# A change to a kernel

A Trainium2 kernel in raw Bass. Each change is traced through the code before it is run; then its result is given, and at the end why.

## The inputs

From the reference program:

~~~python
kernel_name = 'mk_flamingo_gated_d1_seqx_r4_ee61b5'
~~~

The reference program's inputs, by name, type and shape:

~~~text
x: float32 [4, 512, 256]
ctx_1024: float32 [4, 512, 256]
g_xattn: float32 [1]
g_ffn: float32 [1]
L0_xattn_W_proj: float32 [256, 256]
L0_xattn_b_proj: float32 [256]
L0_ffn_Wg: float32 [8, 256]
L0_ffn_W1: float32 [8, 512, 256]
L0_ffn_W2: float32 [8, 512, 256]
L0_ffn_W3: float32 [8, 256, 512]
~~~

## The kernel

This version passes the check below. Parts that the changes do not touch are left out, as marked.

~~~python
from contextlib import ExitStack
import numpy as np
import concourse.bass as bass
from concourse import mybir
F32 = mybir.dt.float32
BF16 = mybir.dt.bfloat16
F16 = mybir.dt.float16
U32 = mybir.dt.uint32
I32 = mybir.dt.int32
ALU = mybir.AluOpType
ACT = mybir.ActivationFunctionType
AX = mybir.AxisListType
P = 128
B, T, D = 4, 512, 256
H, HD, WINDOW = 16, 16, 64
E, FI, TOPK = 8, 512, 2
NTOK = B * T
TPB = T // P
NT = NTOK // P
DB, FB = D // P, FI // P
EPS = 1e-5
Q_SCALE = 1.0 / HD ** 0.5
QUAD = 32
BAND = QUAD + 2 * WINDOW
PARTS = 6 * HD
ROWS = PARTS + 3
GROUP = 4
NG = H // GROUP
SLOTS_OF = (((0, 1, 2), (3, 5), (4,)), ((2, 3, 4), (1, 5), (0,)))
NEG = -1e30
REGION = NTOK + P
NTILES = NTOK * TOPK // P + E - 1
SPARE = E - 1
ROW = D + 2
CHUNK = DB * FI
NCHUNKS = 3 * E
STAGES = (0, 1, 2, 0, 1, 2, 0, 1, 3, 4, 5, 6, 2, 0, 1, 3)
def stage_of(i):
    n = i - E
    before = [m for m in range(n) if STAGES[m] == STAGES[n]]
    return STAGES[n], len(before) + 1, before[-1] + E if before else (E - 1 if STAGES[n] == 2 else None)
X_SCALE = 2.0 ** 11
SPLIT_ORDER = ([(0, e) for e in range(E)] + [(w, e) for w in (1, 2) for e in range(E // 2)] +
               [(w, e) for w in (1, 2) for e in range(E // 2, E)])
C_ID, C_MS, C_MT = 0, P, P + 3 * BAND
C_UP = C_MT + 2 * P
C_ONE = C_UP + P
NCB = C_ONE + P
C_IOTA, C_REG = NCB, NCB + E
C_TILE = C_REG + E
C_DEST = C_TILE + NTILES
C_P = C_DEST + NT
NCF = C_P + 1
SHEADS = [(0, 3), (3, 3), (6, 3), (9, 3), (12, 2), (14, 2)]
NS = len(SHEADS)
P_BUFS = 3
def constants():
    c = np.zeros((P, NCF), np.float32)
    p = np.arange(P)
    c[:, C_ID:C_ID + P] = np.eye(P)
    for kind in range(3):
        ms = c[:, C_MS + kind * BAND:C_MS + (kind + 1) * BAND]
        col = np.arange(BAND)[None, :]
        q = (p % QUAD)[:, None]
        ms[(col < q) | (col > q + 2 * WINDOW)] = NEG
        key = (p // QUAD * QUAD)[:, None] - WINDOW + col
        if kind == 0:
            ms[key < 0] = NEG
        if kind == 2:
            ms[key >= P] = NEG
    col = np.arange(2 * P)[None, :]
    mt = c[:, C_MT:C_MT + 2 * P]
    mt[(col < p[:, None]) | (col > p[:, None] + 2 * WINDOW)] = NEG
    c[:, C_UP:C_UP + P] = p[:, None] < p[None, :]
    c[:, C_ONE:C_ONE + P] = 1.0
    c[:, C_IOTA:C_IOTA + E] = np.arange(E)
    c[:, C_REG:C_REG + E] = np.arange(E) * REGION
    c[:, C_TILE:C_TILE + NTILES] = np.arange(NTILES)
    c[:, C_DEST:C_DEST + NT] = (np.arange(NT)[None, :] * P + p[:, None]).astype(np.int32).view(np.float32)
    c[:, C_P] = p
    pad = np.zeros((E + SPARE, P, ROW), np.float32)
    pad[:, :, D] = (NTOK + p[None, :]).astype(np.int32).view(np.float32)
    return c, pad
SCAN_UNIT = ((6, 7, 8, 9, 10, 11, 12, 13), (0, 1, 1, 2, 2, 3, 3, 4), (0, 1, 1, 2, 2, 3, 3, 4))
LOAD_UNIT = ((6, 7, 8, 9, 10, 11, 12, 13), (6, 7, 8, 9, 10, 11, 12, 13))
PREPARE = {2: ["ln1"], 3: ["xn"], 4: ["qturn"], 13: ["kpart1"], 14: ["ksplit", "qpart1"], 15: ["qsplit"]}
def prepare(b, names):
    made = {"kpart1": ("part1", b, 0), "ksplit": ("split", b, 0), "qpart1": ("part1", b, 1), "qsplit": ("split", b, 1)}
    return [made.get(name, (name, b)) for name in names]
def schedule():
    steps = [("ln1", 0), ("part1", 0, 0), ("split", 0, 0), ("stack", 0, 0), ("xn", 0), ("vcopy", 0), ("qturn", 0),
             ("part1", 0, 1), ("split", 0, 1), ("stack", 0, 1), ("ln1", 1), ("xn", 1)]
    between = {2: [("part1", 1, 0)], 6: [("split", 1, 0), ("stack", 1, 0), ("vcopy", 1)],
               10: [("qturn", 1), ("part1", 1, 1)], 13: [("split", 1, 1), ("stack", 1, 1)]}
    for u in range(NS * TPB):
        steps += [("smax", 0, u)] + between.get(u, [])
    steps += [("mrow", 0), ("mturn", 0)]
    splits = 0
    for b in range(B):
        first, last = (1, 10) if b == 0 else (5, 13)
        taken = 0
        for v in range(4 * NG):
# ... lines 103 to 128 left out
            if b + 1 < B and v == last - 1:
                steps.append(("mrow", b + 1))
            if b + 1 < B and v == last:
                steps.append(("mturn", b + 1))
            if b < B - 1:
                steps += [("wscan", E * b + e) for e in range(E) if SCAN_UNIT[b][e] == v]
                if b < B - 2:
                    steps += [("wload", E * (b + 1) + e) for e in range(E) if LOAD_UNIT[b][e] == v]
                if b == B - 2:
                    steps += {15: [("wpower",)]}.get(v, [])
            else:
                steps += {0: [("wturn",)], 1: [("wcast",)]}.get(v, [])
                if v >= 2:
                    steps.append(("whigh", splits))
                    splits += 1
            if b + 2 < B:
                steps += prepare(b + 2, PREPARE.get(v, []))
    steps.append(("pv", B - 1, 4 * NG - 1))
    steps.append(("yout", B - 1, NG - 1))
    b = B - 1
    highs, lows = iter(range(splits, NCHUNKS)), iter(range(splits - 1, NCHUNKS))
    last = [("yturn", b, NG - 1), "high", ("ynorm", b, NG - 1), ("pturn", b, 0), ("pturn", b, 1), "high", "low", "low",
            ("proj", b, 0), "high", "low", ("proj", b, 1), ("ln2", b), "high", "low", ("xn2", b), "high", "low", ("gturn", b, 0),
            ("gturn", b, 1), "high", ("gate", b, 0), ("gate", b, 1), ("top2", b, 0), ("gates", b, 0), ("rank", b, 0),
            "high", "low", ("scores2", b), ("top2", b, 1), ("gates", b, 1), ("rank", b, 1), ("send", b, 0),
            ("send", b, 1), ("table",)]
    for step in last:
        steps.append(("whigh", next(highs)) if step == "high" else ("wlow", next(lows)) if step == "low" else step)
    steps += [("whigh", i) for i in highs] + [("wlow", i) for i in lows]
    return steps
def routed(b, part):
    if b == B - 1:
        return TPB // 2 * part, TPB // 2 * (part + 1), b + part
    return 0, TPB, b
def post(b, v):
    steps = [[], [("yturn", b, NG - 1), ("ynorm", b, NG - 1)], [("pturn", b, 0)], [("proj", b, 0), ("pturn", b, 1)],
             [("proj", b, 1)], [("ln2", b)], [("xn2", b)], [("gturn", b, 0)], [("gate", b, 0)], [("gturn", b, 1)],
             [("gate", b, 1)], [("top2", b, 0)], [("rank", b, 0), ("gates", b, 0), ("send", b, 0)]]
    return steps[v] if v < len(steps) else []
def build(nc, x, ctx_in, ctx_t, g_xattn, g_ffn, wp, bp, wg, w1, w2, w3, cst, pad, ones, out, xs):
    steps = schedule()
    pm_use = {}
    for step in steps:
        if step[0] in ("wturn", "wcast", "mturn", "yturn", "pturn", "proj", "gturn", "gate", "rank"):
            pm_use[step] = len(pm_use) + 1
    with ExitStack() as stack:
        def sb(name, shape, dt=F32):
            return stack.enter_context(nc.sbuf_tensor(name, shape, dt))
        def bank(name, n=1):
            return stack.enter_context(nc.psum_tensor(name, [P, 512 * n], F32))
        def sem(name):
            return stack.enter_context(nc.semaphore(name))
        CF, CB = sb("CF", [P, NCF]), sb("CB", [P, NCB], BF16)
        X = sb("X", [P, NT, D])
        C = sb("C", [P, 2, TPB, D])
        VA = sb("VA", [P, 2, TPB, H, 2 * HD])
        XN = sb("XN", [P, TPB, DB, HD, H // DB])
        PART = sb("PART", [P, 2, 3, DB, T], BF16)
        RES = sb("RES", [P, DB, T])
        QS = sb("QS", [P, 2, H, T], BF16)
        KS = sb("KS", [P, 2, H, T], BF16)
        PR = sb("PR", [P, P_BUFS, GROUP, 2 * P])
        W1S = sb("W1S", [P, 1 + E, CHUNK])
        CT = W1S[:, 0, :].rearrange("p (b t) -> p b t", b=DB)
        WRAW = W1S[:, 1:1 + E, :]
        WP, WG, BT = sb("WP", [P, DB, D]), sb("WG", [P, DB, E]), sb("BT", [P, D])
        YS = sb("YS", [P, T])
        YN = sb("YN", [P, TPB, D])
        YR = sb("YR", [P, TPB, GROUP])
        TS = sb("TS", [P, 2, DB, P])
        XR = sb("XR", [P, TPB, TOPK, ROW])
        XRH = [XR[:, :, k, 0:D].bitcast(F16) for k in range(TOPK)]
# ... lines 201 to 203 left out
        VE, RS, HALF = sb("VE", [P, 2, TPB]), sb("RS", [P, B, TPB]), sb("HALF", [P, TPB])
        VE2, RS2 = sb("VE2", [P, TPB]), sb("RS2", [P, TPB])
        GT = sb("GT", [P, 2])
        TG = sb("TG", [P, 2])
        MX, MR = sb("MX", [P, 2, TPB, H]), sb("MR", [P, TPB, H])
        MS = sb("MS", [P, TPB, 3, H], BF16)
        MT = sb("MT", [3 * H, 2, T], BF16)
        SC = sb("SC", [P, TPB, E])
        M8, I8 = sb("M8", [P, TPB, 8]), sb("I8", [P, TPB, 8], U32)
        IDF = sb("IDF", [P, TPB, TOPK])
        OH = sb("OH", [P, TOPK, TPB, E])
        PICK = sb("PICK", [P, TPB, E])
        AB, AC = sb("AB", [P, TPB, E], BF16), sb("AC", [P, TPB + 1, E], BF16)
        DF = sb("DF", [P, TPB])
        EX = sb("EX", [P, TPB])
        G2 = sb("G2", [P, TPB, TOPK])
        SLOT, HIT = sb("SLOT", [P, TPB, E]), sb("HIT", [P, TPB, E])
        POSF, POS = sb("POSF", [P, TPB, TOPK]), sb("POS", [P, TPB, TOPK], U32)
        MXW, MW = sb("MXW", [P, 3, E]), sb("MW", [P, 3])
        WE = sb("WE", [P, 3], I32)
        EM, DG = sb("EM", [3, 1]), sb("DG", [3, 3])
        WE2 = sb("WE2", [P, 3])
        UP = sb("UP", [P, 3], I32)
        DOWN = sb("DOWN", [P, 3])
        IDH = sb("IDH", [P, P], F16)
        PPOS = sb("PPOS", [1, E], I32)
        CNT, TIL, END = sb("CNT", [P, E]), sb("TIL", [P, E], I32), sb("END", [P, E])
        TILF, ONE8 = sb("TILF", [P, E]), sb("ONE8", [P, E])
        PAST, BEF = sb("PAST", [1, NTILES, E]), sb("BEF", [1, NTILES, E])
        TE, TB, TR = sb("TE", [1, NTILES]), sb("TB", [1, NTILES]), sb("TR", [1, NTILES])
        TX = sb("TX", [1, 2, NTILES], I32)
        XG = sb("XG", [P, NTILES, 2])
        WF = [W1S[:, :, :].rearrange("p e i -> p (e i)").bitcast(F16),
              KS[:, :, :, :].rearrange("p a h t -> p (a h t)").bitcast(F16),
              QS[:, :, :, :].rearrange("p a h t -> p (a h t)").bitcast(F16)]
        arena = VA[:, :, :, :, :].rearrange("p a t h c -> p (a t h c)")
        STAGE = [C[:, 0, :, :].rearrange("p t d -> p (t d)"), C[:, 1, :, :].rearrange("p t d -> p (t d)"),
                 W1S[:, E, :]] + [arena[:, CHUNK * i:CHUNK * (i + 1)] for i in range(4)]
        SIL = arena[:, 0:2 * FI].rearrange("p (n i) -> p n i", n=2)
        HS = arena[:, 2 * FI:4 * FI].rearrange("p (n i) -> p n i", n=2)
        HH = arena[:, 4 * FI:8 * FI].bitcast(F16).rearrange("p (n s i) -> p n s i", n=4, s=2)
        arena2 = PR[:, :, :, :].rearrange("p a h t -> p (a h t)")
        XT = arena2[:, 0:4 * D].bitcast(F16).rearrange("p (n s b t) -> p n s b t", n=4, s=2, b=DB)
        YO = arena2[:, 4 * D:8 * D].rearrange("p (n d) -> p n d", n=4)
        HT = [half.bitcast(F16).rearrange("p (n s b t) -> p n s b t", n=2, s=2, b=FB)[:, i]
              for half in (W1S[:, E, :], arena2[:, 8 * D:12 * D]) for i in range(2)]
        PAD = PART[:, :, :, :, :].rearrange("p s n b t -> p (s n b t)").bitcast(F32)[:, 0:E * ROW].rearrange(
            "p (e r) -> p e r", e=E)
        PT = [bank("PT0"), bank("PT1")]
        PS = [bank("PS0"), bank("PS1")]
        PK = [bank("PK0"), bank("PK1")]
        PY = bank("PY")
        PM = bank("PM")
# ... lines 257 to 265 left out
        def bank_of(step):
            return tail.get(step, PM)
        def ts_of(step):
            return tail_ts[step[2]] if step in tail else TS
        P1, P2 = [PT[0], PS[0]], [PT[1], PS[1]]
        PYO = [PY, PM]
# ... lines 272 to 296 left out
        w_raw_in = [sem(f"w_raw_in{e}") for e in range(E)]
        stage_in = [sem(f"stage_in{i}") for i in range(max(STAGES) + 1)]
        w_scanned, w_power, em_ready, scales_ready, w_high, w_low = (sem(n) for n in (
            "w_scanned", "w_power", "em_ready", "scales_ready", "w_high", "w_low"))
        gates_ready = sem("gates_ready")
        xhigh_ready, xlow_ready = sem("xhigh_ready"), sem("xlow_ready")
        table_ready, tile_admitted = sem("table_ready"), sem("tile_admitted")
        xt_in = [sem(f"xt_in{i}") for i in range(4)]
        xg_in = [sem(f"xg_in{i}") for i in range(8)]
        ht_in = [sem(f"ht_in{i}") for i in range(4)]
        f_h1, f_sil, f_h2, f_hs, f_high, f_low, f_y, f_yo = (sem(n) for n in (
            "f_h1", "f_sil", "f_h2", "f_hs", "f_high", "f_low", "f_y", "f_yo"))
        x_out, f_added = sem("x_out"), sem("f_added")
        ident = CF[:, C_ID:C_ID + P]
        ident_b = CB[:, C_ID:C_ID + P]
        block = stack.enter_context(nc.Block())
        def raw(i):
            w, e = SPLIT_ORDER[i]
            return WRAW[:, e, :] if w == 0 else STAGE[stage_of(i)[0]]
        def keys_of(t, j):
            lo = P * t + QUAD * j - WINDOW
            return max(0, -lo), min(BAND, T - lo), lo
        def queries_of(kt):
            lo, hi = max(0, P * kt - WINDOW), min(T, P * kt + P + WINDOW)
            return lo, hi, lo - (P * kt - WINDOW)
        def pad_rows(queue, experts):
            queue.wait_ge(pad_in, 16)
            queue.wait_ge(ends_ready, 1)
            for e in experts:
                row = queue.value_load(PPOS[0:1, e:e + 1], min_val=e * REGION, max_val=e * REGION + NTOK)
                queue.dma_start(xs[bass.ds(row, P), :], PAD[:, e, :]).then_inc(spare_out, 16)
        @block.sync
        def _(sp):
            sp.dma_start(X[:, 0:TPB, :], x[0:T, :].rearrange("(t p) d -> p t d", p=P)).then_inc(x_in[0], 16)
            sp.dma_start(CT[:, :, :], ctx_t[:, :, 0:T]).then_inc(ct_in[0], 16)
            sp.dma_start(CF[:, :], cst[:, :]).then_inc(const_in, 16)
            sp.dma_start(C[:, 0, :, :], ctx_in[0:T, :].rearrange("(t p) d -> p t d", p=P)).then_inc(ctx_in_ready[0], 16)
            sp.dma_start(KS[PARTS:ROWS, :, :, :].rearrange("p a h t -> p (a h t)").bitcast(I32), ones
# ... lines 335 to 338 left out
            for step in steps:
# ... lines 340 to 344 left out
                elif step[0] == "wturn":
                    for side in range(2):
                        sp.wait_ge(stack_in[side], 96 * B)
                    sp.dma_start(PAD[:, :, :], pad[0:E].rearrange("e p r -> p e r")).then_inc(pad_in, 16)
                elif step[0] == "whigh":
                    i = step[1]
# ... lines 351 to 356 left out
                    if before is not None:
                        sp.wait_ge(w_low, before + 1)
                    elif stage >= 3:
                        sp.wait_ge(pv_done, 16 * B)
# ... lines 361 to 390 left out
                elif step[0] == "mturn":
# ... lines 392 to 396 left out
                    if b == 0:
                        for e in range(E):
                            sp.dma_start(WRAW[:, e], w2[:, e].rearrange("p b i -> p (b i)")).then_inc(w_raw_in[e], 16)
                        sp.dma_start(xs[E * REGION:E * REGION + SPARE * P, :],
                                     pad[E:E + SPARE].rearrange("e p r -> (e p) r")).then_inc(spare_out, 16)
                    if b + 2 < B:
                        sp.wait_ge(v_ready, b + 1)
                        sp.dma_start(C[:, b % 2, :, :], ctx_in[(b + 2) * T:(b + 3) * T, :].rearrange(
                            "(t p) d -> p t d", p=P)).then_inc(ctx_in_ready[b + 2], 16)
            pad_rows(sp, range(E // 2))
            sp.wait_ge(table_ready, 1)
            sp.wait_ge(sent, 16 * NT * TOPK)
            sp.wait_ge(spare_out, 16 * (1 + E))
            def row_of(j):
                return sp.value_load(TX[0:1, 0, j:j + 1], min_val=0, max_val=(E * REGION + (SPARE - 1) * P))
            def load(j, row):
                sp.dma_start_transpose(XT[:, j % 4, :, :, :].rearrange("p s b t -> p (s b) t"),
                                       xs[bass.ds(row, P), 0:D].bitcast(F16)).then_inc(xt_in[j % 4], 16)
            def turn_h(j):
                if j >= 4:
                    sp.wait_ge(f_y, j - 3)
                sp.wait_ge(f_low, j + 1)
                sp.dma_start_transpose(HT[j % 4][:, :, :, :].rearrange("p s b t -> p (s b) t"),
                                       HH[:, j % 4, :, :].rearrange("p s i -> p (s i)")).then_inc(ht_in[j % 4], 16)
            for j in range(4):
                load(j, row_of(j))
            for j in range(NTILES):
                row = row_of(j + 4) if j + 4 < NTILES else None
                turn_h(j)
                if row is not None:
                    load(j + 4, row)
            sp.wait_ge(x_out, 16 * B)
            sp.wait_ge(f_added, 16 * NTILES)
        @block.gpsimd
        def _(pool):
            done = [0]
            def chain(ins):
                done[0] += 1
                ins.then_inc(pool_step, 1)
                pool.wait_ge(pool_step, done[0])
            pool.memset(HALF[:, :], -0.5).then_inc(setup_done, 1)
            pool.memset(AC[:, 0, :], 0.0).then_inc(setup_done, 1)
            pool.memset(ONE8[:, :], 1.0).then_inc(setup_done, 1)
            pool.wait_ge(setup_done, 3)
            for step in steps:
                kind = step[0]
                if kind == "ln1":
                    b = step[1]
                    pool.wait_ge(var_ready, b + 1)
                    pool.tensor_tensor(RS[:, b, :], VE[:, b % 2, :], HALF[:, :], ALU.pow).then_inc(rstd_ready, 1)
                elif kind == "vcopy":
                    b = step[1]
                    if b == 0:
                        pool.memset(VA[:, :, :, :, HD:2 * HD], 1.0).then_inc(setup_done, 1)
                    pool.wait_ge(ctx_in_ready[b], 16)
                    if b >= 2:
                        pool.wait_ge(pv_done, 16 * (b - 1))
                    pool.tensor_copy(VA[:, b % 2, :, :, 0:HD], C[:, b % 2, :, :].rearrange(
                        "p t (h c) -> p t h c", h=H)).then_inc(v_ready, 1)
                elif kind == "qturn":
                    b = step[1]
                    pool.wait_ge(xn_ready, 4 * (b + 1))
                    pool.wait_ge(bias_done, 1)
                    xt = X[:, 4 * b:4 * b + 4, :]
                    pool.tensor_tensor(xt, xt, BT[:, :].unsqueeze(1).to_broadcast([P, TPB, D]),
                                       ALU.add).then_inc(x_biased, 1)
                elif kind == "ln2":
                    b = step[1]
                    pool.wait_ge(var2_ready, b + 1)
                    pool.tensor_tensor(RS2[:, :], VE2[:, :], HALF[:, :], ALU.pow).then_inc(rstd2_ready, 1)
                    pool.dma_start(out[b * T:(b + 1) * T, :].rearrange("(t p) d -> p t d", p=P),
                                   X[:, TPB * b:TPB * (b + 1), :]).then_inc(x_out, 16)
                elif kind == "gturn" and step[2] == 1:
                    b = step[1]
                    pool.wait_ge(xlow_ready, b + 1)
                    pool.tensor_copy(XRH[1][:, :, D:2 * D], XRH[0][:, :, D:2 * D]).then_inc(rows_copied, 1)
                elif kind == "send":
                    b = step[1]
                    t0, t1, n = routed(*step[1:])
                    pool.wait_ge(pos_ready, n + 1)
                    pool.wait_ge(gates_ready, n + 1)
                    pool.wait_ge(rows_copied, b + 1)
                    for t in range(t0, t1):
                        for k in range(TOPK):
                            pool.indirect_dma_start(
                                xs[:, :], bass.IndirectOffsetOnAxis(POS[:, t, k:k + 1], 0),
                                XR[:, t, k, :], None).then_inc(sent, 16)
            def scatter(j):
                pool.wait_ge(f_yo, j + 1)
                if j:
                    pool.wait_ge(f_added, 16 * j)
                pool.sem_inc(tile_admitted, 1)
                pool.indirect_dma_start(out[:, :], bass.IndirectOffsetOnAxis(XG[:, j, 0:1].bitcast(U32), 0),
                                        YO[:, j % 4, :], None, compute_op=ALU.add).then_inc(f_added, 16)
            pool.wait_ge(x_out, 16 * B)
            for j in range(NTILES):
                scatter(j)
        @block.scalar
        def _(act):
            for step in steps:
                kind = step[0]
                if kind in ("pturn", "gturn") and step[1] < B - 2:
                    act.wait_ge(pm_full, pm_use[step])
                    nc.scalar.activation(TS[:, :, :, :], PM[:, :].rearrange("p (t b q) -> p t b q", t=2, b=DB),
                                         ACT.Copy).then_inc(pm_free, 1)
                if kind == "part1":
# ... lines 503 to 528 left out
                elif kind == "yout":
                    b, g = step[1:]
                    act.wait_ge(pv_done, 16 * b + 4 * g + 4)
                    if b + g > 0:
                        before = 4 * b + g - 1
                        act.wait_ge(pm_free, pm_use["yturn", before // NG, before % NG])
                    nc.scalar.activation(YS[:, :], PY[:, :], ACT.Copy).then_inc(y_out, 1)
                elif kind == "gturn":
                    b, k = step[1:]
# ... lines 538 to 560 left out
            def beside(j):
                row = act.value_load(TX[0:1, 0, j:j + 1], min_val=0, max_val=(E * REGION + (SPARE - 1) * P))
                act.dma_start(XG[:, j, :], xs[bass.ds(row, P), D:D + 2]).then_inc(xg_in[j % 8], 16)
            def silu(j):
                act.wait_ge(f_h1, j + 1)
                nc.scalar.activation(SIL[:, j % 2, :], P1[j % 2][:, :], ACT.Silu, scale=DOWN[:, 0:1]).then_inc(f_sil, 1)
            def high(j):
                act.wait_ge(f_hs, j + 1)
                if j >= 4:
                    act.wait_ge(ht_in[j % 4], 16 * (j // 4))
                nc.scalar.activation(HH[:, j % 4, 0, :], HS[:, j % 2, :], ACT.Copy).then_inc(f_high, 1)
            act.wait_ge(table_ready, 1)
            act.wait_ge(sent, 16 * NT * TOPK)
            act.wait_ge(spare_out, 16 * (1 + E))
            for j in range(4):
# ... lines 576 to 584 left out
        def _(dve):
            done = [0]
            use = [0]
            def chain(ins):
                done[0] += 1
                ins.then_inc(dve_step, 1)
                dve.wait_ge(dve_step, done[0])
            def pm_used():
                use[0] += 1
                dve.wait_ge(pm_full, pm_use[("yturn",) + step[1:] if step[0] == "ynorm" else step])
            def table():
                chain(nc.vector.tensor_scalar(TIL[:, :], CNT[:, :], 1.0 / P, (P - 1) / P - (P - 1) / (2 * P),
                                              ALU.mult, ALU.add))
                chain(nc.vector.tensor_copy(TILF[:, :], TIL[:, :]))
                chain(nc.vector.tensor_tensor_scan(END[:, :], ONE8[:, :], TILF[:, :], 0.0, ALU.mult, ALU.add))
                chain(nc.vector.tensor_tensor(
                    PAST[:, :, :], CF[0:1, C_TILE:C_TILE + NTILES].unsqueeze(2).to_broadcast([1, NTILES, E]),
                    END[0:1, :].unsqueeze(1).to_broadcast([1, NTILES, E]), ALU.is_ge))
                chain(nc.vector.tensor_reduce(TE[:, :], PAST[:, :, :], AX.X, ALU.add))
                chain(nc.vector.tensor_tensor(BEF[:, :, :], PAST[:, :, :],
                                              TILF[0:1, :].unsqueeze(1).to_broadcast([1, NTILES, E]), ALU.mult))
                chain(nc.vector.tensor_reduce(TB[:, :], BEF[:, :, :], AX.X, ALU.add))
                chain(nc.vector.tensor_tensor(TB[:, :], CF[0:1, C_TILE:C_TILE + NTILES], TB[:, :], ALU.subtract))
                chain(nc.vector.tensor_scalar(TB[:, :], TB[:, :], float(P), None, ALU.mult))
                chain(nc.vector.scalar_tensor_tensor(out=TR[:, :], in0=TE[:, :], scalar=float(REGION), in1=TB[:, :],
                                                     op0=ALU.mult, op1=ALU.add))
                chain(nc.vector.tensor_copy(TX[:, 0, :], TR[:, :]))
                nc.vector.tensor_scalar(TX[:, 1, :], TE[:, :], float(E - 1), None, ALU.min).then_inc(table_ready, 1)
            for step in steps:
                kind = step[0]
                if kind == "ln1":
                    b = step[1]
                    dve.wait_ge(x_in[b], 16)
                    for t in range(TPB):
                        last = nc.vector.bn_stats(ST1[:, t, :], X[:, 4 * b + t, :])
# ... lines 620 to 622 left out
                    chain(last)
                    nc.vector.tensor_scalar(VE[:, b % 2, :], MV[:, b, :, 1], EPS, None, ALU.add).then_inc(var_ready, 1)
                elif kind == "xn":
                    b = step[1]
# ... lines 627 to 630 left out
                    for t in range(TPB):
                        nc.vector.tensor_scalar(
                            XN[:, t, :, :, :], X[:, 4 * b + t, :].rearrange("p (h b c) -> p b c h", b=DB, h=H // DB),
                            MV[:, b, t, 0:1], RS[:, b, t:t + 1], ALU.subtract, ALU.mult).then_inc(xn_ready, 1)
                    if b == 0:
                        dve.wait_ge(const_in, 16)
                        nc.vector.tensor_copy(CB[:, :], CF[:, 0:NCB]).then_inc(cb_ready, 1)
                        nc.vector.tensor_copy(IDH[:, :], ident).then_inc(cb_ready, 1)
                elif kind == "split":
# ... lines 640 to 653 left out
                    if (b, side) == (0, 1):
                        dve.wait_ge(tanh_done, 1)
                        nc.vector.tensor_scalar(BT[:, :], BT[:, :], TG[:, 0:1], None, ALU.mult).then_inc(bias_done, 1)
                elif kind == "smax":
                    b, t, u = step[1], step[2] // NS, step[2] % NS
# ... lines 659 to 661 left out
                    nc.vector.tensor_reduce(
                        MX[:, b % 2, t, h0:h0 + nh],
                        PS[i % 2][:, 0:nh * BAND].rearrange("p (h c) -> p h c", h=nh),
                        AX.X, ALU.max).then_inc(max_taken, 1)
                elif kind == "mrow":
                    b = step[1]
# ... lines 668 to 682 left out
                elif kind == "ynorm":
# ... lines 684 to 687 left out
                    nc.vector.tensor_tensor(
                        YN[:, :, g * 64:(g + 1) * 64].rearrange("p t (h c) -> p t h c", h=GROUP),
                        y[:, :, :, 0:HD], YR[:, :, :].unsqueeze(3).to_broadcast([P, TPB, GROUP, HD]),
                        ALU.mult).then_inc(pm_free, 1)
                elif kind in ("pturn", "gturn") and step[1] < B - 2:
                    use[0] += 1
# ... lines 694 to 697 left out
                elif kind == "proj":
# ... lines 699 to 701 left out
                    nc.vector.scalar_tensor_tensor(
                        out=X[:, i:i + 2, :], in0=bank_of(step)[:, :].rearrange("p (t d) -> p t d", t=2), scalar=TG[:, 0:1],
                        in1=X[:, i:i + 2, :], op0=ALU.mult, op1=ALU.add).then_inc(pm_free, 1)
                    dve.wait_ge(pm_free, use[0])
                elif kind == "ln2":
# ... lines 707 to 712 left out
                    chain(last)
                    nc.vector.tensor_scalar(VE2[:, :], MV2[:, :, 1], EPS, None, ALU.add).then_inc(var2_ready, 1)
                elif kind == "xn2":
                    b = step[1]
# ... lines 717 to 720 left out
                    for t in range(TPB):
                        nc.vector.tensor_scalar(XN2[:, t, :], X[:, 4 * b + t, :], MV2[:, t, 0:1],
                                                RS2[:, t:t + 1], ALU.subtract, ALU.mult).then_inc(xn2_ready, 1)
                elif kind == "wscan":
                    i = step[1]
                    dve.wait_ge(w_raw_in[i % E], 16 * (i // E + 1))
                    nc.vector.tensor_reduce(MXW[:, (i // E + 1) % 3, i % E:i % E + 1], WRAW[:, i % E], AX.X, ALU.max,
                                            apply_absolute_value=True).then_inc(w_scanned, 1)
                elif kind == "wpower":
                    dve.wait_ge(w_scanned, NCHUNKS)
                    chain(nc.vector.tensor_reduce(MW[:, :], MXW[:, :, :], AX.X, ALU.max))
                    chain(nc.vector.tensor_scalar(MW[:, :], MW[:, :], 2.0 ** -30, None, ALU.max))
                    nc.vector.tensor_scalar(WE[:, :], MW[:, :].bitcast(I32), 0x7F800000, None,
                                            ALU.bitwise_and).then_inc(w_power, 1)
                elif kind == "wturn":
                    pm_used()
                    nc.vector.tensor_reduce(EM[:, :], PM[0:3, 0:P], AX.X, ALU.max).then_inc(pm_free, 1)
                    dve.wait_ge(pm_free, use[0])
                    nc.vector.tensor_scalar(DG[:, :], CF[0:3, C_ID:C_ID + 3], EM[:, 0:1], None,
                                            ALU.mult).then_inc(em_ready, 1)
                elif kind == "wcast":
                    pm_used()
# ... lines 743 to 750 left out
                    nc.vector.tensor_scalar(DOWN[:, 2:3], DOWN[:, 2:3], WE2[:, 0:1], 2.0 ** -27 * D * D,
                                            ALU.mult, ALU.mult).then_inc(scales_ready, 1)
                elif kind == "wlow":
                    i = step[1]
# ... lines 755 to 757 left out
                    nc.vector.scalar_tensor_tensor(
                        out=WF[w][:, at + CHUNK:at + 2 * CHUNK], in0=raw(i),
                        scalar=UP[:, w:w + 1].bitcast(F32), in1=WF[w][:, at:at + CHUNK],
                        op0=ALU.mult, op1=ALU.subtract).then_inc(w_low, 1)
                elif kind == "table":
                    table()
                elif step == ("gate", B - 1, 1):
                    pass
                elif kind in ("gate", "scores2"):
# ... lines 767 to 769 left out
                    if half == 0:
                        dve.wait_ge(xhigh_ready, 2 * b + 1)
                        nc.vector.scalar_tensor_tensor(
                            out=XRH[0][:, :, D:2 * D], in0=XN2, scalar=X_SCALE, in1=XRH[0][:, :, 0:D],
                            op0=ALU.mult, op1=ALU.subtract).then_inc(xlow_ready, 1)
                    pm_used()
                    nc.vector.tensor_copy(SC[:, 2 * half:2 * half + 2, :],
# ... lines 777 to 821 left out
                elif kind == "rank":
# ... lines 823 to 827 left out
                    if b == B - 1 and t1 == TPB:
                        chain(nc.vector.tensor_copy(CNT[:, :], bank_[:, nt * E:nt * E + E]))
                        nc.vector.tensor_tensor(PPOS[:, :], CNT[0:1, :], CF[0:1, C_REG:C_REG + E],
                                                ALU.add).then_inc(ends_ready, 1)
                    nc.vector.tensor_tensor(SLOT[:, t0:t1, :], bank_[:, 0:nt * E].rearrange("p (t e) -> p t e", t=nt),
                                            reg, ALU.add).then_inc(pm_free, 1)
                    dve.wait_ge(pm_free, use[0])
                    for k in range(TOPK):
                        chain(nc.vector.tensor_tensor(HIT[:, t0:t1, :], OH[:, k, t0:t1, :], SLOT[:, t0:t1, :], ALU.mult))
                        chain(nc.vector.tensor_reduce(POSF[:, t0:t1, k], HIT[:, t0:t1, :], AX.X, ALU.add))
                    if b >= 1:
                        dve.wait_ge(sent, 16 * TOPK * TPB * b)
                    nc.vector.tensor_copy(POS[:, t0:t1, :], POSF[:, t0:t1, :]).then_inc(pos_ready, 1)
            def product(j):
                dve.wait_ge(f_sil, j + 1)
                dve.wait_ge(f_h2, j + 1)
                nc.vector.scalar_tensor_tensor(out=HS[:, j % 2, :], in0=P2[j % 2][:, :], scalar=DOWN[:, 1:2],
                                               in1=SIL[:, j % 2, :], op0=ALU.mult, op1=ALU.mult).then_inc(f_hs, 1)
                dve.wait_ge(f_high, j + 1)
                nc.vector.tensor_tensor(HH[:, j % 4, 1, :], HS[:, j % 2, :], HH[:, j % 4, 0, :],
                                        ALU.subtract).then_inc(f_low, 1)
            def gated(j):
                dve.wait_ge(xg_in[j % 8], 16 * (j // 8 + 1))
                if j >= 4:
                    dve.wait_ge(f_added, 16 * (j - 3))
                dve.wait_ge(f_y, j + 1)
                nc.vector.tensor_scalar(YO[:, j % 4, :], PYO[j % 2][:, 0:D], XG[:, j, 1:2], DOWN[:, 2:3],
                                        ALU.mult, ALU.mult).then_inc(f_yo, 1)
            for j in range(NTILES + 3):
                if j < NTILES:
                    product(j)
                if j >= 3:
                    gated(j - 3)
        @block.tensor
        def _(pe):
            use, last_use = [0], [0]
            def pm_take():
                if last_use[0]:
                    pe.wait_ge(pm_free, last_use[0])
                use[0] += 1
                last_use[0] = use[0]
            def keep_warm(n):
                for _ in range(n):
                    nc.tensor.matmul(PY[:, :], ident_b, CB[:, 0:512], start=True, stop=True)
            pe.wait_ge(const_in, 16)
            for step in steps:
                kind = step[0]
                if kind == "qturn":
                    b = step[1]
                    if b:
                        pe.wait_ge(parts_ready[1], 2 * b - 1)
                    for t in range(TPB):
                        pe.wait_ge(xn_ready, 4 * b + t + 1)
                        for blk in range(DB):
                            last = nc.tensor.transpose(PT[blk][:, t * P:(t + 1) * P],
                                                       XN[:, t, blk, :, :].rearrange("p c h -> p (c h)"), ident)
                        last.then_inc(q_turned, 1)
                elif kind == "smax":
                    b, t, u = step[1], step[2] // NS, step[2] % NS
                    if step == ("smax", 0, 0):
                        pe.wait_ge(cb_ready, 1)
                        keep_warm(10)
                        pe.wait_ge(parts_ready[1], 2)
                        keep_warm(22)
# ... lines 892 to 925 left out
                elif kind == "wturn":
                    pe.wait_ge(w_power, 1)
                    pm_take()
                    nc.tensor.transpose(PM[0:3, 0:P], WE[:, :].bitcast(F32), ident).then_inc(pm_full, 1)
                elif kind == "wcast":
                    pe.wait_ge(em_ready, 1)
                    pm_take()
                    nc.tensor.matmul(PM[:, 0:3], CF[0:3, C_ONE:C_ONE + P], DG[:, :], start=True,
                                     stop=True).then_inc(pm_full, 1)
                elif kind == "score":
                    b, v, pair = step[1:]
# ... lines 937 to 979 left out
                elif kind in ("pturn", "gturn"):
                    b, half = step[1:]
                    if kind == "pturn":
                        pe.wait_ge(pm_free, pm_use["yturn", b, NG - 1])
                    elif b == B - 1:
                        pe.wait_ge(xn2_ready, 4 * b + 2 * half + 2)
# ... lines 986 to 1012 left out
                elif kind == "rank":
                    t0, t1, before = routed(*step[1:])
                    bank_, n = bank_of(step), (t1 - t0) * E
                    pe.wait_ge(sel_ready, before + 1)
                    if step in tail:
                        use[0] += 1
# ... lines 1019 to 1026 left out
                    nc.tensor.matmul(bank_[:, n:n + E], CB[:, C_ONE:C_ONE + P], AC[:, t1, :],
                                     start=False, stop=True, skip_group_check=True).then_inc(pm_full, 1)
            def expert(j):
                return pe.value_load(TX[0:1, 1, bass.ds(j, 1)], min_val=0, max_val=E - 1)
            def products(bank_, turned, blocks, w, e, n, done):
                pairs = [(blk, s, t) for blk in range(blocks) for s, t in ((0, 0), (0, 1), (1, 0))]
                for i, (blk, s, t) in enumerate(pairs):
                    last = nc.tensor.matmul(bank_[:, 0:n], turned[:, s, blk, :],
                                            WF[w][:, bass.ds(e * (2 * CHUNK) + t * CHUNK + blk * n, n)],
                                            start=(i == 0), stop=(i == len(pairs) - 1))
                last.then_inc(done, 1)
            def hidden(j, r, e):
                pe.wait_ge(xt_in[r % 4], 4 * (j - r % 4) + 16)
                products(P1[r % 2], XT[:, r % 4], DB, 0, e, FI, f_h1)
                products(P2[r % 2], XT[:, r % 4], DB, 1, e, FI, f_h2)
            def outputs(j, r, e):
                pe.wait_ge(ht_in[r % 4], 4 * (j - r % 4) + 16)
                products(PYO[r % 2], HT[r % 4], FB, 2, e, D, f_y)
            pe.wait_ge(pm_free, use[0])
            pe.wait_ge(cb_ready, 2)
            pe.wait_ge(table_ready, 1)
            pe.wait_ge(sent, 16 * NT * TOPK)
            keep_warm(8)
            pe.wait_ge(w_low, NCHUNKS)
            first = [expert(j) for j in range(3)]
            hidden(0, 0, first[0])
            hidden(1, 1, first[1])
            pe.wait_ge(f_hs, 1)
            hidden(2, 2, first[2])
            def steady(j, r, again=True):
                e_next, e = expert(j + 3), expert(j)
                pe.wait_ge(f_hs, j + 2)
                hidden(j + 3, r + 3, e_next)
                if again:
                    pe.wait_ge(f_yo, j - 1)
                outputs(j, r, e)
# ... lines 1063 to 1074 left out
_OUT = (B, T, D)
def kernel(**inputs):
# ... lines 1077 to 1079 left out
    def rows(w, blocks):
        w = np.swapaxes(w, -1, -2)
        w = w.reshape(*w.shape[:-2], blocks, P, w.shape[-1])
        return np.ascontiguousarray(np.moveaxis(w, -2, 0))
    cst, pad = constants()
    arrays = {
        "x": np.ascontiguousarray(a["x"].reshape(NTOK, D)),
        "ctx_in": np.ascontiguousarray(a["ctx_1024"].reshape(NTOK, D)),
        "ctx_t": np.ascontiguousarray(a["ctx_1024"].reshape(NTOK, H // DB, DB, HD).transpose(3, 1, 2, 0).reshape(
            P, DB, NTOK)),
        "g_xattn": np.ascontiguousarray(a["g_xattn"]),
        "g_ffn": np.ascontiguousarray(a["g_ffn"]),
        "wp": rows(a["L0_xattn_W_proj"], DB),
        "bp": np.ascontiguousarray(a["L0_xattn_b_proj"]),
        "wg": rows(a["L0_ffn_Wg"], DB),
        "w1": rows(a["L0_ffn_W1"], DB),
        "w2": rows(a["L0_ffn_W2"], DB),
        "w3": rows(a["L0_ffn_W3"], FB),
        "cst": cst,
        "pad": pad,
        "ones": np.full((3, B // 2 * H * T // 2), 0x3F803F80, np.int32),
    }
    nc = _bacc.Bacc("TRN2", target_bir_lowering=False, num_devices=1)
    args = {k: nc.dram_tensor(k, v.shape, mybir.dt.from_np(v.dtype), kind="ExternalInput").ap()
            for k, v in arrays.items()}
    out = nc.dram_tensor("out", (NTOK + P, D), F32, kind="ExternalOutput").ap()
    xs = nc.dram_tensor("xs", (E * REGION + SPARE * P, ROW), F32, kind="Internal").ap()
    build(nc, out=out, xs=xs, **args)
    r = _run(nc, [arrays], core_ids=[0])
    return r.results[0]["out"][:NTOK].reshape(_OUT)
~~~

## The check

Each version is built for the chip and then run in the instruction-level simulator with its race detector on. The run must end, and the outputs must be finite and agree with the reference within bounds. A version can fail by a data race, a semaphore race, a deadlock, NaN or inf, wrong values, a read of memory that it has not written, or a refusal by the build. The simulator fills memory that was never written with NaN and refuses most reads of bytes that still belong to an earlier tile.

## Change 1, to the kernel above

~~~diff
--- before.py
+++ after.py
@@ -49,7 +49,8 @@
 C_IOTA, C_REG = NCB, NCB + E
 C_TILE = C_REG + E
 C_DEST = C_TILE + NTILES
-C_P = C_DEST + NT
+C_HALF = C_DEST + NT
+C_P = C_HALF + NTILES
 NCF = C_P + 1
 SHEADS = [(0, 3), (3, 3), (6, 3), (9, 3), (12, 2), (14, 2)]
 NS = len(SHEADS)
@@ -77,6 +78,7 @@
     c[:, C_REG:C_REG + E] = np.arange(E) * REGION
     c[:, C_TILE:C_TILE + NTILES] = np.arange(NTILES)
     c[:, C_DEST:C_DEST + NT] = (np.arange(NT)[None, :] * P + p[:, None]).astype(np.int32).view(np.float32)
+    c[:, C_HALF:C_HALF + NTILES] = np.arange(NTILES) % 2 * 0.5 - 0.25
     c[:, C_P] = p
     pad = np.zeros((E + SPARE, P, ROW), np.float32)
     pad[:, :, D] = (NTOK + p[None, :]).astype(np.int32).view(np.float32)
@@ -138,7 +140,7 @@
                     steps += {15: [("wpower",)]}.get(v, [])
             else:
                 steps += {0: [("wturn",)], 1: [("wcast",)]}.get(v, [])
-                if v >= 2:
+                if 2 <= v < 4 * NG - 1:
                     steps.append(("whigh", splits))
                     splits += 1
             if b + 2 < B:
@@ -146,8 +148,8 @@
     steps.append(("pv", B - 1, 4 * NG - 1))
     steps.append(("yout", B - 1, NG - 1))
     b = B - 1
-    highs, lows = iter(range(splits, NCHUNKS)), iter(range(splits - 1, NCHUNKS))
-    last = [("yturn", b, NG - 1), "high", ("ynorm", b, NG - 1), ("pturn", b, 0), ("pturn", b, 1), "high", "low", "low",
+    highs, lows = iter(range(splits, NCHUNKS)), iter(range(splits, NCHUNKS))
+    last = ["high", ("yturn", b, NG - 1), "high", ("ynorm", b, NG - 1), ("pturn", b, 0), ("pturn", b, 1), "high", "low", "low",
             ("proj", b, 0), "high", "low", ("proj", b, 1), ("ln2", b), "high", "low", ("xn2", b), "high", "low", ("gturn", b, 0),
             ("gturn", b, 1), "high", ("gate", b, 0), ("gate", b, 1), ("top2", b, 0), ("gates", b, 0), ("rank", b, 0),
             "high", "low", ("scores2", b), ("top2", b, 1), ("gates", b, 1), ("rank", b, 1), ("send", b, 0),
@@ -231,7 +233,7 @@
         TILF, ONE8 = sb("TILF", [P, E]), sb("ONE8", [P, E])
         PAST, BEF = sb("PAST", [1, NTILES, E]), sb("BEF", [1, NTILES, E])
         TE, TB, TR = sb("TE", [1, NTILES]), sb("TB", [1, NTILES]), sb("TR", [1, NTILES])
-        TX = sb("TX", [1, 2, NTILES], I32)
+        TX, TN = sb("TX", [1, 3, NTILES], I32), sb("TN", [1, NTILES], I32)
         XG = sb("XG", [P, NTILES, 2])
         WF = [W1S[:, :, :].rearrange("p e i -> p (e i)").bitcast(F16),
               KS[:, :, :, :].rearrange("p a h t -> p (a h t)").bitcast(F16),
@@ -306,7 +308,8 @@
         ht_in = [sem(f"ht_in{i}") for i in range(4)]
         f_h1, f_sil, f_h2, f_hs, f_high, f_low, f_y, f_yo = (sem(n) for n in (
             "f_h1", "f_sil", "f_h2", "f_hs", "f_high", "f_low", "f_y", "f_yo"))
-        x_out, f_added = sem("x_out"), sem("f_added")
+        x_out = sem("x_out")
+        f_added = [sem("f_added0"), sem("f_added1")]
         ident = CF[:, C_ID:C_ID + P]
         ident_b = CB[:, C_ID:C_ID + P]
         block = stack.enter_context(nc.Block())
@@ -426,7 +429,8 @@
                 if row is not None:
                     load(j + 4, row)
             sp.wait_ge(x_out, 16 * B)
-            sp.wait_ge(f_added, 16 * NTILES)
+            for r in range(2):
+                sp.wait_ge(f_added[r], 16 * ((NTILES + 1 - r) // 2))
         @block.gpsimd
         def _(pool):
             done = [0]
@@ -482,12 +486,16 @@
                                 xs[:, :], bass.IndirectOffsetOnAxis(POS[:, t, k:k + 1], 0),
                                 XR[:, t, k, :], None).then_inc(sent, 16)
             def scatter(j):
+                before = pool.value_load(TX[0:1, 2, j:j + 1], min_val=16, max_val=16 * NTILES) if j else None
                 pool.wait_ge(f_yo, j + 1)
+                if j >= 2:
+                    pool.wait_ge(f_added[j % 2], 16 * (j // 2))
                 if j:
-                    pool.wait_ge(f_added, 16 * j)
+                    pool.wait_ge(f_added[(j + 1) % 2], before)
                 pool.sem_inc(tile_admitted, 1)
                 pool.indirect_dma_start(out[:, :], bass.IndirectOffsetOnAxis(XG[:, j, 0:1].bitcast(U32), 0),
-                                        YO[:, j % 4, :], None, compute_op=ALU.add).then_inc(f_added, 16)
+                                        YO[:, j % 4, :], None, compute_op=ALU.add).then_inc(f_added[j % 2], 16)
+            pool.wait_ge(table_ready, 1)
             pool.wait_ge(x_out, 16 * B)
             for j in range(NTILES):
                 scatter(j)
@@ -604,6 +612,9 @@
                 chain(nc.vector.tensor_tensor(BEF[:, :, :], PAST[:, :, :],
                                               TILF[0:1, :].unsqueeze(1).to_broadcast([1, NTILES, E]), ALU.mult))
                 chain(nc.vector.tensor_reduce(TB[:, :], BEF[:, :, :], AX.X, ALU.add))
+                chain(nc.vector.scalar_tensor_tensor(out=TN[:, :], in0=TB[:, :], scalar=0.5,
+                                                     in1=CF[0:1, C_HALF:C_HALF + NTILES], op0=ALU.mult, op1=ALU.add))
+                chain(nc.vector.tensor_scalar(TX[:, 2, :], TN[:, :], 1.0, 16.0, ALU.max, ALU.mult))
                 chain(nc.vector.tensor_tensor(TB[:, :], CF[0:1, C_TILE:C_TILE + NTILES], TB[:, :], ALU.subtract))
                 chain(nc.vector.tensor_scalar(TB[:, :], TB[:, :], float(P), None, ALU.mult))
                 chain(nc.vector.scalar_tensor_tensor(out=TR[:, :], in0=TE[:, :], scalar=float(REGION), in1=TB[:, :],
@@ -849,7 +860,7 @@
             def gated(j):
                 dve.wait_ge(xg_in[j % 8], 16 * (j // 8 + 1))
                 if j >= 4:
-                    dve.wait_ge(f_added, 16 * (j - 3))
+                    dve.wait_ge(f_added[j % 2], 16 * ((j - 4) // 2 + 1))
                 dve.wait_ge(f_y, j + 1)
                 nc.vector.tensor_scalar(YO[:, j % 4, :], PYO[j % 2][:, 0:D], XG[:, j, 1:2], DOWN[:, 2:3],
                                         ALU.mult, ALU.mult).then_inc(f_yo, 1)
@@ -866,11 +877,17 @@
                     pe.wait_ge(pm_free, last_use[0])
                 use[0] += 1
                 last_use[0] = use[0]
-            def keep_warm(n):
+            def keep_warm(n, bank_=PY):
                 for _ in range(n):
-                    nc.tensor.matmul(PY[:, :], ident_b, CB[:, 0:512], start=True, stop=True)
+                    nc.tensor.matmul(bank_[:, :], ident_b, CB[:, 0:512], start=True, stop=True)
+            idle = {("pv", B - 1, 4 * NG - 1): (3, PK[0]), ("yturn", B - 1, NG - 1): (3, PK[0]),
+                    ("pturn", B - 1, 1): (3, PK[0]), ("proj", B - 1, 1): (10, PK[0]), ("gturn", B - 1, 1): (3, PS[0])}
             pe.wait_ge(const_in, 16)
-            for step in steps:
+            for before, step in zip([None] + steps, steps + [None]):
+                if before in idle:
+                    keep_warm(*idle[before])
+                if step is None:
+                    break
                 kind = step[0]
                 if kind == "qturn":
                     b = step[1]
~~~

### Trace

1. The hunks, in order.
 - Constants: `C_HALF`, 39 columns before `C_P`, filled with `arange % 2 * 0.5 - 0.25`.
 - Schedule: the last batch emits `whigh` only for v 2 to 14; one `high` moves after `yout`; `lows` starts at `splits`.
 - SBUF: `TX` gets a third row; `TN` is new.
 - Semaphores: `f_added` becomes two, by tile parity. The SP end waits, `scatter` and `gated` follow.
 - Pool: a `value_load` of `TX[0:1, 2, j:j+1]`, a register wait, and a wait on `table_ready`.
 - Table: two vector ops write `TN` and `TX[:, 2, :]`.
 - PE: `keep_warm` takes a bank; `idle` adds matmuls on `PK[0]` and `PS[0]`; the step loop is zipped with its predecessor.

2. Sizes. NTILES = 2048*2/128 + 7 = 39. NCF becomes 1120+8+8+39+16+39+1 = 1231, so CF is 4924 bytes. Growth is 156 (CF) + 156 (TX) + 156 (TN) = 468 bytes per partition. The large tensors CF through XR come to 202,940 bytes: 4924+2240+16384+8192+16384+4096+12288+4096+32768+32768+12288+36864+3136+2048+4096+64+2048+8256. The printed small ones, VE through XG with TN, come to 9,208. The sum is 212,148 against about 212,800, the roughly 208 KiB that the Trainium skill's SBUF page gives as usable. That leaves about 700 bytes. Lines 201 to 203 are left out; ST1, MV and MV2 are used, which at typical shapes are a few hundred bytes. It appears to fit, with a small remaining risk.

3. Do the column moves break a reader? `C_P` is read, if at all, by name, and the host array and CF both use NCF. `CB[:, :]` copies only 0:NCB. All names shift together, so this closes.

4. Schedule. v = 2..14 gives 13 highs, 0 to 12, and `splits` = 13. Before, there were 14 highs and lows resumed at 13. The in-loop `wlow` lines are left out, but the old resume point shows that 0 to 12 were emitted there, the last needing high 12. High 12 is now at v = 14, before v = 15. The tail then gives high 13, high 14, high 15, low 13, low 14. Each low follows its high. SP's load for i = 13 has n = 5, stage 2, previous holder m = 2, that is i = 10, and waits `w_low` >= 11. Low 10 comes earlier in the loop, so no cycle forms. Nine highs in `last` cover 13 to 21, and the final comprehension takes 22 and 23.

5. The table. TB at that point is s, the first tile of the expert that owns tile j. The number of other-parity tiles below s is floor(s/2) for even j and ceil(s/2) for odd j.
 - Even j: s = 4 gives 1.75, wanted 2; s = 5 gives 2.25, wanted 2.
 - Odd j: s = 4 gives 2.25, wanted 2; s = 5 gives 2.75, wanted 3.
 All need rounding to nearest on the int32 write. TIL relies on the same: CNT = 1 gives 0.504, wanted 1; CNT = 128 gives 1.496, wanted 1. A truncating write would make one-token experts empty, so nearest is established. `TX[:, 2, :]` is then 16*max(TN, 1), at least 16 and at most 16*20, inside the load bounds.
 Operands are SBUF on partition 0 with matching shapes. `chain` waits after each op, and the last table op raises `table_ready`, on which Pool now waits before its loads.

6. Semaphore arithmetic. scatter(1): own parity has no wait; `f_added[0]` >= 16 means tile 0. scatter(2): `f_added[0]` >= 16, and `f_added[1]` >= 16. scatter(20): `f_added[0]` >= 160, tiles 0 to 18 even. scatter(38): `f_added[0]` >= 304, 19 even tiles. The Trainium skill's DMA page warns that two DMAs in flight on one semaphore can fill each other's count. Here each parity's next DMA is issued only after `pool.wait_ge(f_added[j % 2], 16 * (j // 2))`, so one is in flight per semaphore, and that warning is met. SP ends on 20*16 and 19*16, matching 20 even and 19 odd tiles.

7. YO slots. gated(4) waits `f_added[0]` >= 16, tile 0; gated(5) waits `f_added[1]` >= 16, tile 1; gated(38) waits 16*18, even tiles 0 to 34. 34 is 38-4, the earlier user of slot 2. The slot reuse closes.

8. Register wait and deadlock. PE already waits on values formed from a loop variable, `4 * (j - r % 4) + 16`. Every target in `scatter` concerns tiles below j, and the floor of 16 asks only for tile 0 or tile 1 when j >= 1. No cycle.

9. Warm-up matmuls. After pv 15 of the last batch, do readers of `PK[0]` remain? The lines for pv, exp and the `tail` bank map are left out (partly left out: kernel), so the bank assignments of pturn, proj and gturn cannot be checked. The loop's `before` is rebound inside `rank`, but zip rebinds it on the next trip, and `idle` is consulted only at the top. The `None` step breaks. Nothing printed shows a fault.

10. Which adds may now be in flight together? Tiles j-1 and j of one expert, since the other-parity wait stops at s. Do they share rows of `out`? A token reaches an expert at most once, and only an expert's last tile holds pad rows, so real experts' tiles name disjoint rows. Tiles of different experts stay ordered: own parity in full, other parity up to s. That closes for TE < 8.

11. The spare tiles. For j >= END[7], TE = 8 and TB = total tiles, so they are treated as one more expert with s = total. What rows do they name? `pad[:, :, D] = (NTOK + p[None, :])` puts the same 128 indices into every block, the SPARE blocks included, and SP copies `pad[E:E + SPARE]` to the spare region. Every spare tile therefore adds into out[2048:2176]. Take total = 36: tiles 36, 37, 38 are spare. scatter(37) waits `f_added[1]` >= 16*18, tiles 1 to 35 odd, and `f_added[0]` >= 16*18, tiles 0 to 34 even. Tile 36 is the 19th even tile and is not covered.

12. Does anything else order 36 before 37? `f_yo` >= 38 comes from gated(37), which waits `f_added[1]` up to tile 33 and `f_y`. PE's `f_yo` waits concern the product and not its DMA. Pool issue order does not order completion: the DMA page says an accumulate reads its destination and writes later, and another write landing between is lost. The two accumulates read and write identical DRAM rows unordered. Two spares exist when total <= 37; rounding eight counts up adds about four to 32 on average, so this is likely.

13. Would it change values? Pad rows carry zero data and gate 0, and the host drops rows from NTOK on, so the output stays right. Only the race detector can object. Passing `send` DMAs into `xs[:, :]` are mutually unordered with disjoint rows, so whole-tensor overlap is not what it flags; either actual rows are compared or indirect destinations are skipped. The second would let this version through.

14. Weighing. Parity counts, slot reuse and schedule close; space and the hidden banks leave small doubts. The strongest finding is the unordered pair of accumulates by consecutive spare tiles onto out[2048:2176]. The forecast is a data race, with real doubt about how indirect DRAM rows are tracked.

Verdict before the run: it fails with a data race (chance of passing: 42 in 100).

### Result

The version failed with a data race.

~~~text
RaceCondition: Single-core race (core 0)
READ(out) without proper synchronization with prior op WRITE(out) that updates f_added1 to 304, but this READ only waited on f_added1 >= 288. Both are SDMA packets (numbered per (queue, engine) ring, over the whole run, in the order their producers registered them): prior is packet #73 on SWDGE queue 0 (qPoolDynamic) engine 0; current is packet #74 on SWDGE queue 0 (qPoolDynamic) engine 0: same ring (engine 0), but no packet from #73 up to (not including) #74 carries DMB, and a bit on the later packet itself orders nothing before it. Remedy: DMB on the earlier packet (or one between them) if t [cut]
Prior Instruction I-1803 :  PL DMACopy out=[dt.float32@out_set:[[256, 2176], [1, 256]]] in=[dt.float32@PR_set+1280:[[3072, 128], [1, 256]], dt.uint32@XG_set+74:[[78, 128], [1, 1]], R[Pool_last_index_1801]] queue=qPoolDynamic mode=Copy oob_is_err=True cce_op=AluOpType.add single_packet=False ant_dge_precooked=False  update:S[f_added1]+=16
Current Instruction I-1819 :  PL DMACopy out=[dt.float32@out_set:[[256, 2176], [1, 256]]] in=[dt.float32@PR_set+1536:[[3072, 128], [1, 256]], dt.uint32@XG_set+76:[[78, 128], [1, 1]], R[Pool_last_index_1817]] queue=qPoolDynamic mode=Copy oob_is_err=True cce_op=AluOpType.add single_packet=False ant_dge_precooked=False  update:S[f_added0]+=16
~~~

## Trying a fix

Steps 11 and 12 found it: `XG_set+74` and `+76` are tiles 37 and 38, and `f_added1 >= 288` stops at tile 35, short of 304. A repair must separate the spare tiles' rows of `out`; giving each spare block its own indices keeps the overlap.

~~~diff
--- before.py
+++ after.py
@@ -82,5 +82,6 @@
     c[:, C_P] = p
     pad = np.zeros((E + SPARE, P, ROW), np.float32)
-    pad[:, :, D] = (NTOK + p[None, :]).astype(np.int32).view(np.float32)
+    discard = P * np.maximum(np.arange(E + SPARE) - E, 0)[:, None]
+    pad[:, :, D] = (NTOK + discard + p[None, :]).astype(np.int32).view(np.float32)
     return c, pad
 SCAN_UNIT = ((6, 7, 8, 9, 10, 11, 12, 13), (0, 1, 1, 2, 2, 3, 3, 4), (0, 1, 1, 2, 2, 3, 3, 4))
@@ -1120,5 +1121,5 @@
     args = {k: nc.dram_tensor(k, v.shape, mybir.dt.from_np(v.dtype), kind="ExternalInput").ap()
             for k, v in arrays.items()}
-    out = nc.dram_tensor("out", (NTOK + P, D), F32, kind="ExternalOutput").ap()
+    out = nc.dram_tensor("out", (NTOK + SPARE * P, D), F32, kind="ExternalOutput").ap()
     xs = nc.dram_tensor("xs", (E * REGION + SPARE * P, ROW), F32, kind="Internal").ap()
     build(nc, out=out, xs=xs, **args)
~~~

Spare block k now names rows from 2048 + 128k, at most 2943 of 2944, so consecutive spare adds are disjoint. The first shares rows only with real tiles' padding, which both parity waits cover. SBUF does not grow. The accumulates still read unwritten discard rows, as the passing kernel did, and the host drops them. Left-out bank assignments could hide another fault, but the run reached tile 38, which makes a pass likely. Chance of passing: 88 in 100.

The patched version passed the check.

The patched version passed, so the separate discard rows remove the overlap, and no wait was added. It costs only a larger `out`, 2944 rows against 2176. "A repair must separate the spare tiles' rows" is too strong: making each spare tile wait for the one before would also do, at the cost of their overlap. The remark about left-out bank assignments was a guess. The patched version was not run on a chip.

## Why change 1 failed

The rule comes from the Trainium skill's DMA page: an accumulate reads its destination and writes it later, so another accumulate on the same bytes has to wait for its semaphore, even on the same ring. Before the change, `pool.wait_ge(f_added, 16 * j)` ordered every add behind all earlier ones, so shared discard rows needed no protection of their own.

On a chip the race exists but harms nothing: the pad gate is 0 and the host keeps only `[:NTOK]`. Not run.

The trace in hindsight. The forecast was right, by the true cause; steps 11 and 12 decided it. Step 11's example, total 36 with tiles 36 and 37, is a legal case, but the run reported 37 and 38, so the total was likely 37.

Step 4 is false: "Nine highs in `last` cover 13 to 21". There are eight, covering 13 to 20, and the comprehension takes 21, 22 and 23; nothing depends on it.

The patched version's pass settles step 2's space doubt and, for this check, step 9's hidden banks, since it keeps both. It settles step 13's too: rows are compared, and disjoint accumulates pass. Steps 4 and 9 rested partly on left-out lines.

To carry over. When a full chain of accumulating scatters is relaxed to let tiles of one group overlap, list the destination rows of every group, padding and spare tiles included, and check that two tiles now unordered share none.
